# A change to a kernel

A Trainium2 kernel in raw Bass. Each change is traced through the code before it is run; then its result is given, and at the end why.

## The inputs

From the reference program:

~~~python
kernel_name = 'mk_gnn_preln_d4_gnn_r16_48b6d7'
~~~

The reference program's inputs, by name, type and shape:

~~~text
x: float32 [6250, 128]
src: int32 [106250]
dst: int32 [106250]
edge_weight: float32 [106250]
L0_gnn_reaction_features: float32 [3125, 128]
L0_gnn_W: float32 [2, 128, 128]
L0_gnn_att: float32 [2, 256]
L0_gnn_bias: float32 [2, 128]
L0_gnn_gamma: float32 [2, 128]
L0_gnn_beta: float32 [2, 128]
L1_gnn_mW1: float32 [256, 128]
L1_gnn_mb1: float32 [128]
L1_gnn_mW2: float32 [128, 128]
L1_gnn_mb2: float32 [128]
L1_gnn_uW1: float32 [256, 128]
L1_gnn_ub1: float32 [128]
L1_gnn_uW2: float32 [128, 128]
L1_gnn_ub2: float32 [128]
L2_gnn_W_src: float32 [128, 128]
L2_gnn_b_src: float32 [128]
L2_gnn_W_dst: float32 [128, 128]
L2_gnn_b_dst: float32 [128]
L2_gnn_W1a: float32 [128, 128]
L2_gnn_W1b: float32 [128, 128]
L2_gnn_b1: float32 [128]
L2_gnn_W2: float32 [128, 128]
L2_gnn_b2: float32 [128]
L2_gnn_W3: float32 [128, 128]
L2_gnn_b3: float32 [128]
L2_gnn_ln_g: float32 [128]
L2_gnn_ln_b: float32 [128]
L2_gnn_Wg1a: float32 [128, 128]
L2_gnn_Wg1b: float32 [128, 128]
L2_gnn_bg1: float32 [128]
L2_gnn_Wg2: float32 [128, 1]
L2_gnn_bg2: float32 [1]
L2_gnn_W_out: float32 [128, 128]
L2_gnn_b_out: float32 [128]
L3_gnn_W1: float32 [128, 128]
L3_gnn_a_src1: float32 [4, 32]
L3_gnn_a_dst1: float32 [4, 32]
L3_gnn_b1: float32 [128]
L3_gnn_W2: float32 [128, 128]
L3_gnn_a_src2: float32 [4, 32]
L3_gnn_a_dst2: float32 [4, 32]
L3_gnn_b2: float32 [128]
~~~

## The kernel

This version passes the check below. Parts that the changes do not touch are left out, as marked.

~~~python
from collections import namedtuple
from contextlib import ExitStack
import numpy as np
import concourse.bass as bass
from concourse import mybir
F32 = mybir.dt.float32
I32 = mybir.dt.int32
BF16 = mybir.dt.bfloat16
ALU = mybir.AluOpType
ACT = mybir.ActivationFunctionType
AX = mybir.AxisListType
N = 6250
# ... lines 13 to 18 left out
TC = 8
CH = 104
C1 = TC * CH
NP = CH // 2
CW = NB * TC
SLOTS = 32
ONACT = 10
NG = 232
NT = 4 * NG
PIECES = 128 * NT // SLOTS
U = 8
BIG = 1e30
TINY = 1e-37
EPS = 1e-5
TW = 132
GROUPS = [(b, min(4, NB - b)) for b in range(0, NB, 4)]
NGR = len(GROUPS)
NO = NG // 2
UO = 4
TW3 = 142
RAISED = {
    "a": dict(oh=1, pt=1, ot=1, e1=1, e2=1, e3=1, n1=1, xr=1, xt=1, tm=1, m1=1, m2=1, m3=1, m4=1, m5=1,
              m6=1, ns=1, s2=1, p2=1, ex=1, p3=1, r=1, ag=1, xa=1, xb=1),
# ... lines 42 to 55 stand in the diff
CREDIT = 16
SORTED = dict(oh=2 * NP, pt=2 * NP, va=2 * NP, e1=2 * NP, e2=2 * NP, p2=2 * NP, r=2 * NP, ex=2 * NP, ag=2 * NP, xa=2 * NP,
              n1=2, m1=2, m2=2, m3=2, m4=2, xr=2, xt=2, tm=2, e3=2, ns=2, s2=2, xb=2, p3=2)
def raised_before(p):
    at = Signals(*(CREDIT + SORTED.get(n, 0) + sum(TURNS[k] * RAISED[k].get(n, 0) for k in ORDER[:p]) for n in NAMES))
    ring = [sum((128 if k == "e" else 64) * len(range(s, TURNS[k], RING[k])) for k in ORDER[:p] if s < RING[k])
            for s in range(8)]
    return at, ring
def kept_before(p):
    return sum(KEPT[k] * (TURNS[k] // 4) for k in ORDER[:p])
def turn(j, u, lag, n=NG, unroll=U):
    if isinstance(j, int) and not 0 <= j - lag < n:
        return None
    return j - lag, (u - lag) % unroll
def sweep(late, body, n=NG, unroll=U):
    for j in range(n + late):
        body(j, j % unroll)
# ... lines 73 to 75 left out
def build(nc, a, out):
    ctx = ExitStack()
    dram = lambda n, s, d=F32: nc.dram_tensor(n, s, d, kind="Internal").ap()
    sb = lambda n, s, d=F32: ctx.enter_context(nc.sbuf_tensor(n, s, d))
    sem = lambda n: ctx.enter_context(nc.semaphore(n))
    with ctx:
        recd = [dram(f"pieces{o}", (PIECES + 128, 2 * SLOTS)) for o in range(2)]
        tab = {w: dram(f"tab{w}", (NB * 128, w)) for w in (TW, TW3, 128, 256)}
        oht = [dram(f"onehots{o}", (NG, 128, 768)) for o in range(2)]
        bitd = [dram(f"bits{o}", (NG, 15, 512), BF16) for o in range(2)]
# ... lines 86 to 96 left out
        WK = sb("WK", [128, 8704])
        ident = sb("ident", [128, 128])
        iof = sb("iof", [128, 128])
        PS = ctx.enter_context(nc.psum_tensor("PS", [128, 8, 512], F32))
# ... lines 101 to 115 left out
        s_own = {"ve": sem("own_ve"), "po": sem("own_po"), "ac": sem("own_ac")}
# ... lines 117 to 131 left out
        def room(areas, *shape):
            n = int(np.prod(shape))
            area = next(x for x in areas if x[1] + n <= x[0].shape[1])
            v = area[0][:, area[1]:area[1] + n]
            area[1] += n
            names = "abcd"[:len(shape)]
            if len(shape) == 1:
                return v
            return v.rearrange("p (" + " ".join(names) + ") -> p " + " ".join(names),
                               **{names[i]: shape[i] for i in range(1, len(shape))})
        S = Signals(*(sem("p_" + n) for n in NAMES))
        s_ring = [sem(f"ring{r}") for r in range(8)]
        OB = [t[:, 784 * i:784 * i + 784].bitcast(BF16) for t, n in
              ((flat(X[:, :, :]), 8), (flat(ACC[:, :, :]), 8), (flat(H[:, :, :]), 8), (WK[:, 0:1568], 2)) for i in range(n)]
        OB = [v[:, 2 * CW * i:2 * CW * i + 2 * CW] for v in OB for i in range(2)]
        of_x = 16
        assert len(OB) == NP
        OHL = [WK[:, 1568 + 2048 * i:3616 + 2048 * i].rearrange("p (t n) -> p t n", n=128) for i in range(2)]
# ... lines 150 to 152 left out
        nch = [room(tables_area, NB) for _ in range(2)]
        cti, pdi, pli, fri, rwi, lsi, tci = (room(tables_area, NB).bitcast(I32) for _ in range(7))
        pad, cum, base, last_, tch, cut, nz, pkb = (room(tables_area, NB) for _ in range(8))
        first, place, step = (room(tables_area, NB + 1) for _ in range(3))
# ... lines 157 to 159 left out
        srci, dsti, ti = (room(sort_area, C1).bitcast(I32) for _ in range(3))
        tf = room(sort_area, C1)
        words = room(sort_area, 3, C1)
        blkb = [room(sort_area, C1 // 2).bitcast(BF16) for _ in range(2)]
        V = room(sort_area, 2 * CW)
        PROD = [room(sort_area, 16, SLOTS, 2) for _ in range(2)]
        OHH = room(sort_area, 16, SLOTS)
        LT, ZS = room(sort_area, 64).bitcast(BF16), room(sort_area, 104).bitcast(BF16)
# ... lines 168 to 171 left out
        qi, ji, ii = (room(sort_area, 2, 16).bitcast(I32) for _ in range(3))
# ... lines 173 to 175 left out
        gi, gl, go = (WK[:, 1568 + NT * i:1568 + NT * (i + 1)].bitcast(I32) for i in range(3))
# ... lines 177 to 183 left out
        s_mark, s_below, s_pk, s_row, s_rowt, s_rowi = S.oh, S.n1, S.m1, S.m2, S.m3, S.m4
        s_rank, s_v, s_q, s_slot, s_prod, s_ohd, s_oha, s_pm, s_ev = S.pt, S.va, S.e1, S.e2, S.p2, S.r, S.ex, S.ag, S.xa
        s_sc = [sem(f"scattered{o}") for o in range(2)]
        s_rec = [sem("records0"), sem("records1")]
        s_cb, s_cq, s_bq, s_bc, s_bl, s_blr, s_back, s_sorted = S.xr, S.xt, S.tm, S.e3, S.ns, S.s2, S.xb, S.p3
# ... lines 189 to 235 left out
                own(ve, "ve", ve.tensor_scalar(ti, key, 7, None, ALU.arith_shift_right))
                own(ve, "ve", ve.tensor_copy(blkb[o], ti))
                own(ve, "ve", ve.tensor_scalar(ti, key, 127, None, ALU.bitwise_and))
                own(ve, "ve", ve.tensor_copy(tf, ti))
                own(ve, "ve", ve.tensor_copy(words[:, 2 * o, :], oth))
                own(ve, "ve", ve.scalar_tensor_tensor(tf, words[:, 2 * o, :], 128.0, tf, ALU.mult, ALU.add))
                own(ve, "ve", ve.tensor_scalar(words[:, 2 * o, :], tf, 1.0, None, ALU.add))
# ... lines 243 to 247 left out
        def count_pe(pe, o, k):
            pe.wait_ge(s_mark, NP * o + k + 1)
            for c in (2 * k, 2 * k + 1):
                mm = pe.matmul(PS[0:CH, 6, 0:CW], ZS[:, CH - 1 - c:2 * CH - 1 - c], OB[k][:, CW * (c % 2):CW * (c % 2) + CW],
                               start=c == 0, stop=c == CH - 1)
            if k == NP - 1:
                mm.then_inc(s_count, 1)
# ... lines 255 to 264 left out
            own(ve, "ve", ve.tensor_copy(tots.rearrange("p (b t) -> p b t", t=TC), bt(tot)))
            own(ve, "ve", ve.tensor_tensor_scan(sums, mask[0:CH, :], tots, 0.0, ALU.mult, ALU.add))
            ve.tensor_tensor(bt(tsum), sums.rearrange("p (b t) -> p b t", t=TC), bt(tot), ALU.subtract)
            ve.wait_ge(s_below, o + 1)
            own(ve, "ve", ve.tensor_scalar(cti, cnt, 255.0, None, ALU.add))
            own(ve, "ve", ve.tensor_scalar(pdi, cti, 8, 8, ALU.arith_shift_right, ALU.arith_shift_left))
            own(ve, "ve", ve.tensor_copy(pad, pdi))
            own(ve, "ve", ve.tensor_tensor_scan(cum, one49[0:CH, :], pad, 0.0, ALU.mult, ALU.add))
            own(ve, "ve", ve.tensor_tensor(base, cum, pad, ALU.subtract))
            own(ve, "ve", ve.tensor_tensor(pli, base, pre, ALU.add))
            ve.tensor_scalar(rwi, pli, 5, None, ALU.arith_shift_right)
            own(ve, "ve", ve.tensor_scalar(fri, pli, SLOTS - 1, None, ALU.bitwise_and))
            own(ve, "ve", ve.tensor_tensor(last_, n, fri, ALU.add))
            ve.tensor_scalar(nz, n, 0.0, None, ALU.is_gt)
            own(ve, "ve", ve.tensor_scalar(lsi, last_, float(SLOTS - 1), None, ALU.add))
            own(ve, "ve", ve.tensor_scalar(tci, lsi, 5, None, ALU.arith_shift_right))
            own(ve, "ve", ve.tensor_tensor(tch, nz, tci, ALU.mult))
            own(ve, "ve", ve.tensor_tensor_scan(cut, one49[0:CH, :], tch, 0.0, ALU.mult, ALU.add))
            ve.tensor_copy(first[:, NB:NB + 1], cut[:, NB - 1:NB])
            own(ve, "ve", ve.tensor_tensor(first[:, 0:NB], cut, tch, ALU.subtract))
            own(ve, "ve", ve.scalar_tensor_tensor(pkb, first[:, 0:NB], float(SLOTS), fri, ALU.mult, ALU.add))
            ve.tensor_tensor(bt(pk), bt(tsum), pkb.unsqueeze(2).broadcast_to([CH, NB, TC]), ALU.add).then_inc(s_pk, 1)
            own(ve, "ve", ve.tensor_tensor(place[:, 0:NB], rwi, first[:, 0:NB], ALU.subtract))
            ve.tensor_copy(step[:, 0:1], place[:, 0:1])
            own(ve, "ve", ve.tensor_tensor(step[:, 1:NB + 1], place[:, 1:NB + 1], place[:, 0:NB], ALU.subtract))
# ... lines 290 to 293 left out
                own(ve, "ve", ve.tensor_tensor(mb, first.unsqueeze(1).broadcast_to([CH, 64, NB + 1]),
                                               iof[0:CH, 64 * h:64 * h + 64].unsqueeze(2).broadcast_to([CH, 64, NB + 1]), ALU.is_le))
                own(ve, "ve", ve.tensor_tensor(mb, mb, step.unsqueeze(1).broadcast_to([CH, 64, NB + 1]), ALU.mult))
                own(ve, "ve", ve.tensor_reduce(rowf[:, 64 * h:64 * h + 64], mb, AX.X, ALU.add))
# ... lines 298 to 300 left out
        def rank_pe(pe, o, k):
# ... lines 302 to 304 left out
            for c in range(2):
                out_ = PS[:, 2 * (x % 2) + c, 0:CW]
                pe.matmul(out_, LT[:, :], OB[k][:, CW * c:CW * c + CW], start=True, stop=False)
                mm = pe.matmul(out_, ident[0:CH, 2 * k + c:2 * k + c + 1].broadcast_to([CH, 128]), pk, start=False, stop=True)
            mm.then_inc(s_rank, 1)
        def place_pe(pe, o):
# ... lines 311 to 314 left out
            for k in range(NP):
# ... lines 316 to 323 left out
                for t in range(16):
                    mm = pe.matmul(PS[:, 4 + x % 2, 64 * (t // TC):64 * (t // TC) + 64], OHL[x % 2][:, t, :],
                                   PROD[x % 2][:, t, :, :].rearrange("p i w -> p (i w)"), start=t % TC == 0, stop=t % TC == TC - 1)
                mm.then_inc(s_pm, 1)
# ... lines 328 to 343 left out
            own(ve, "ve", ve.tensor_copy(qi[:, r, :], qf[:, r, :]))
            ve.tensor_scalar(ii[:, r, :], qi[:, r, :], SLOTS - 1, None, ALU.bitwise_and)
            own(ve, "ve", ve.tensor_scalar(ji[:, r, :], qi[:, r, :], 5, None, ALU.arith_shift_right))
# ... lines 347 to 349 left out
            own(ve, "ve", ve.tensor_tensor(OHH, iof[:, 0:SLOTS].unsqueeze(1).broadcast_to([128, 16, SLOTS]),
                                           ii[:, r, :].unsqueeze(2).broadcast_to([128, 16, SLOTS]), ALU.is_equal))
# ... lines 352 to 358 left out
        def place_ac(ac):
            for x in range(2 * NP + 1):
# ... lines 361 to 369 left out
                if x >= 1:
# ... lines 371 to 375 left out
                    ac.activation(OUT[y % 4], PS[:, 4 + y % 2, 0:128], ACT.Copy).then_inc(s_ev, 1)
# ... lines 377 to 406 left out
            own(ve, "ve", ve.tensor_scalar(cbi[0:NB, o:o + 1], PS[0:NB, 0, 480 + o:481 + o], 255.0, None, ALU.add))
            own(ve, "ve", ve.tensor_scalar(cbi[0:NB, o:o + 1], cbi[0:NB, o:o + 1], 8, None, ALU.arith_shift_right))
            ve.tensor_copy(cbq[0:NB, o:o + 1], cbi[0:NB, o:o + 1]).then_inc(s_cq, 1)
            ve.wait_ge(s_bq, o + 1)
            own(ve, "ve", ve.tensor_copy(bsq[0:NB, o:o + 1], PS[0:NB, 0, 490 + o:491 + o]))
# ... lines 412 to 414 left out
        def ordered_pe(pe, o):
# ... lines 416 to 418 left out
            for w in range(2):
                for c in range(8):
                    piece = LD[o].rearrange("p (c s w) -> p c s w", c=8, w=2)[:, c, :, w]
                    mm = pe.matmul(PS[:, 4 * o + 2 * w + c // 4, 116 * (c % 4):116 * (c % 4) + 116], piece, ident[0:116, 0:116],
                                   start=True, stop=True)
            mm.then_inc(s_back, 1)
        def ordered_ve(ve, o):
# ... lines 426 to 428 left out
            own(ve, "ve", ve.tensor_scalar(half(gi), named, -1.0, None, ALU.add))
            ve.tensor_copy(half(WGT[:, o, :]), weight)
            ve.tensor_scalar(gl, gi, 127, None, ALU.bitwise_and).then_inc(s_sorted, 1)
            ve.wait_ge(s_sorted, o + 1)
            ve.tensor_tensor(LOW[:, o, :], gl, gi, ALU.min)
            own(ve, "ve", ve.tensor_scalar(go, gi, 7, None, ALU.arith_shift_right))
            own(ve, "ve", ve.scalar_tensor_tensor(gi, go, 0.0, spread, ALU.is_lt, ALU.mult))
            own(ve, "ve", ve.tensor_tensor(IDX[:, o, :], go, gi, ALU.add))
            if o == 1:
                own(ve, "ve", ve.tensor_scalar(IDX[:, 2, :], IDX[:, 1, :], RF - 1, None, ALU.min))
# ... lines 439 to 449 left out
        def stats_ve(ve, T, n):
# ... lines 451 to 457 left out
            ve.tensor_scalar(RSN, MVN[:, :, 1], EPS, None, ALU.add).then_inc(s_var, 1)
            ve.wait_ge(s_rstd, n)
        def stats_po(po, n):
            po.wait_ge(s_var, n)
            po.tensor_tensor(RSN, RSN, PWN, ALU.pow).then_inc(s_rstd, 1)
# ... lines 463 to 470 left out
        def blocks(eng, o, g, n=2):
            _, v = nc.values_load_multi_w_load_instructions(
# ... lines 473 to 494 left out
        s_kd = [sem(f"k_kept{i}") for i in range(4)]
        s_k0 = [sem(f"k_kept0{i}") for i in range(4)]
# ... lines 497 to 503 left out
        def streamed(eng, p, g, r):
            base, n = kept_before(p), KEPT[ORDER[p]]
            eng.wait_ge(s_kd[r % 4], base + n * (g // 4 + 1) if isinstance(g, int) else (g - r % 4) * (n // 4) + (base + n))
        def stream_sp(sp, p, o, ST):
            at, ring = raised_before(p)
# ... lines 509 to 512 left out
            own(ve, "ve", ve.tensor_copy(part(0), whole))
            own(ve, "ve", ve.tensor_tensor(tmp, whole, part(0), ALU.subtract))
            own(ve, "ve", ve.tensor_copy(part(1), tmp))
            own(ve, "ve", ve.tensor_tensor(part(2), tmp, part(1), ALU.subtract))
        def bits_ve(ve):
            own(ve, "ve", ve.tensor_copy(pidi, pidx))
# ... lines 519 to 524 left out
            own(ve, "ve", ve.tensor_scalar(bbi, pidx, 7.0, None, ALU.is_ge))
            own(ve, "ve", ve.tensor_scalar(bsc, bbi, -2.0, 1.0, ALU.mult, ALU.add))
# ... lines 527 to 548 left out
        def k1_sp(sp):
# ... lines 550 to 554 left out
            for i in range(4):
                sp.wait_ge(s_kd[i], kept_before(2))
        def f_sp(sp, p):
            at, ring = raised_before(p)
            for g in range(NG):
                sp.wait_ge(S.ag, at.ag + g - 3)
                sp.dma_start(fST[:, g % 4, :], oht[1][g]).then_inc(s_kd[g % 4], 16)
            for i in range(4):
                sp.wait_ge(s_k0[i], 32 * (NG // 4))
# ... lines 564 to 571 left out
        def a_po(po, p):
            meet(po)
            at, ring = raised_before(p)
# ... lines 575 to 577 left out
        def a_ve(ve, p, l):
            at, ring = raised_before(p)
            def body(j, u):
# ... lines 581 to 589 left out
                if x:
                    gx, rx = x
                    vx = blocks(ve, 0, gx)
                    ve.wait_ge(S.ag, at.ag + gx + 1)
# ... lines 594 to 614 left out
                if f:
                    gf, rf = f
                    ve.tensor_tensor(aOH[:, rf, :, :], io4, low(0, gf), ALU.is_equal).then_inc(S.oh, 1)
                if w:
                    gw, rw = w
                    qw = rw % 2
                    we = WGT[:, 0, four(gw)]
                    ve.wait_ge(S.ex, at.ex + gw + 1)
                    ve.tensor_tensor(aEW[:, qw, :], aEX[:, rw, 0:4], we, ALU.mult).then_inc(S.p3, 1)
                    ve.tensor_copy(aR[:, qw, :, 128], aEX[:, rw, 0:4])
                    ve.scalar_tensor_tensor(aR[:, qw, :, 129], we, -1.0, we, ALU.mult, ALU.max)
# ... lines 626 to 631 left out
                if w:
                    ve.wait_ge(S.p3, at.p3 + gw + 1)
                    ve.tensor_tensor(aR[:, qw, :, 0:128], aG[:, rw, :, 0:128],
                                     aEW[:, qw, :].unsqueeze(2).broadcast_to([128, 4, 128]), ALU.mult).then_inc(S.r, 1)
# ... lines 636 to 665 left out
            own(ve, "ve", ve.tensor_scalar(aVA, LOW[:, 0, :], 0.0, None, ALU.is_ge))
            meet(ve)
            sweep(8, body)
        def a_ac(ac, p):
            at, ring = raised_before(p)
            def body(j, u):
                if f := turn(j, u, 1):
                    g, r = f
                    ac.wait_ge(S.oh, at.oh + g + 1)
                    ac.wait_ge(S.xr, at.xr + g)
                    ac.activation(aN1, aOH[:, r, :, :].rearrange("p k n -> p (k n)"), ACT.Identity, bias=aNB,
                                  scale=BIG).then_inc(S.n1, 1)
                    ac.wait_ge(s_ring[r], landed(g, r, 8, ring[r]))
                    ac.wait_ge(S.xt, at.xt + g - 3)
                    ac.wait_ge(S.n1, at.n1 + g + 1)
                    for k in range(4):
                        i = ac.activation(aXR[:, r % 4, k, :], aN1[:, 128 * k:128 * k + 128], ACT.Identity,
                                          bias=aG[:, r, k, 128:129])
                    i.then_inc(S.xr, 1)
                    ac.wait_ge(S.pt, at.pt + g + 1)
                    ac.wait_ge(S.s2, at.s2 + g - 3)
                    ac.activation(aOT[:, r % 4, :], PS[:, 4, :], ACT.Copy).then_inc(S.ot, 1)
# ... lines 688 to 692 left out
            sweep(5, body)
        def a_pe(pe, p):
            at, ring = raised_before(p)
            def node(g, r, ks):
                for k in ks:
                    mm = pe.matmul(as2[:, k, :], aOT[:, r % 4, 128 * k:128 * k + 128], aY[:, r % 4, k // 2, 1:3],
                                   start=True, stop=True)
                return mm
            def body(j, u):
# ... lines 702 to 707 left out
                if f := turn(j, u, 6):
# ... lines 709 to 711 left out
                    for k in range(4):
                        mm = pe.matmul(aAG(r, k // 2), aOH[:, r, k, :], aR[:, r % 2, k, 0:130], start=k % 2 == 0,
                                       stop=k % 2 == 1)
                    mm.then_inc(S.ag, 1)
                if e:
                    node(*e, (2, 3)).then_inc(S.s2, 1)
                if f := turn(j, u, 0):
                    g, r = f
                    pe.wait_ge(S.oh, at.oh + g + 1)
                    pe.wait_ge(S.ot, at.ot + g)
                    for k in range(4):
                        t = pe.transpose(PS[:, 4, 128 * k:128 * k + 128], aOH[:, r, k, :], ident[:, :])
                    t.then_inc(S.pt, 1)
# ... lines 725 to 732 left out
            sweep(6, body)
        fb = [[WK[:, 0:8704], 0]]
        bG, bOH, bOT, bR = room(fb, 4, 4, TW), room(fb, 8, 4, 128), room(fb, 2, 512), room(fb, 2, 4, 133)
        bE, bLR, bDD, bVA, bEW = (room(fb, 2, 4) for _ in range(5))
        bEX = room(fb, 4, 4)
        fb2 = [[B2[:, 100:NB * 260], 0]]
        bTBt = [room(fb2, 256).bitcast(BF16) for _ in range(4)]
        bTBb = [room(fb2, 256)[0:15, :].bitcast(BF16) for _ in range(4)]
        AGb = lambda r, k: PS[:, 4 + r % 2, 256 * k:256 * k + 129]
        def add_ve(ve, at, o, g, r, AG):
            v = blocks(ve, o, g)
            ve.wait_ge(S.ag, at.ag + g + 1)
# ... lines 745 to 750 left out
        def onehot_ve(ve, at, o, g, r, OH):
            ve.wait_ge(S.ag, at.ag + g - 7)
            ve.tensor_tensor(OH[:, r, :, :], io4, low(o, g), ALU.is_equal).then_inc(S.oh, 1)
        def sum_pe(pe, at, g, r, OH, R, AG, ahead):
            pe.wait_ge(S.r, at.r + g + 1)
            pe.wait_ge(S.xb, at.xb + g + 1 - ahead)
            for k in range(4):
                mm = pe.matmul(AG(r, k // 2), OH[:, r, k, :], R[:, r % 2, k, 0:129], start=k % 2 == 0, stop=k % 2 == 1)
            mm.then_inc(S.ag, 1)
        def turn_pe(pe, at, g, r, OH, bank, ahead):
            pe.wait_ge(S.oh, at.oh + g + 1)
            pe.wait_ge(S.ot, at.ot + g + 1 - ahead)
            for k in range(4):
                t = pe.transpose(PS[:, bank, 128 * k:128 * k + 128], OH[:, r, k, :], ident[:, :])
            t.then_inc(S.pt, 1)
        def turned_ac(ac, at, g, r, OT, bank):
            ac.wait_ge(S.pt, at.pt + g + 1)
            ac.wait_ge(S.sv, at.sv + g - 1)
            ac.activation(OT[:, r % 2, :], PS[:, bank, :], ACT.Copy).then_inc(S.ot, 1)
        def b_po(po, p):
            at, ring = raised_before(p)
            for g in range(NG):
                po.wait_ge(S.r, at.r + g - 3)
                rows_po(po, p, 2, tab[TW], bG, g)
        def b_ve(ve, p):
            at, ring = raised_before(p)
            def body(j, u):
                if f := turn(j, u, 6):
                    add_ve(ve, at, 1, *f, AGb)
                if f := turn(j, u, 4):
# ... lines 781 to 784 left out
                    ve.wait_ge(S.ag, at.ag + g - 1)
                    ve.scalar_tensor_tensor(bR[:, q, :, 128], w2, -1.0, w2, ALU.mult, ALU.max)
                    ve.tensor_tensor(bEW[:, q, :], bEX[:, r % 4, :], w2, ALU.mult).then_inc(S.p3, 1)
                    ve.wait_ge(S.p3, at.p3 + g + 1)
                    ve.tensor_tensor(bR[:, q, :, 0:128], bG[:, r % 4, :, 0:128],
                                     bEW[:, q, :].unsqueeze(2).broadcast_to([128, 4, 128]), ALU.mult).then_inc(S.r, 1)
                if f := turn(j, u, 3):
                    g, r = f
                    q = r % 2
                    ve.wait_ge(s_ring[r % 4], landed(g, r, 4, ring[r % 4]))
                    ve.wait_ge(S.sv, at.sv + g + 1)
# ... lines 796 to 806 left out
                if f := turn(j, u, 0):
                    kept(ve, 1, *f)
                    onehot_ve(ve, at, 1, *f, bOH)
            sweep(6, body)
        def b_ac(ac, p):
            at, ring = raised_before(p)
            def body(j, u):
# ... lines 814 to 818 left out
                if f := turn(j, u, 1):
                    g, r = f
                    kept(ac, 1, g, r)
                    ac.wait_ge(S.pt, at.pt + g + 1)
                    ac.activation(bTBt[r % 4], PS[:, r % 2, :], ACT.Copy).then_inc(s_kt, 1)
                    turned_ac(ac, at, g, r, bOT, r % 2)
                if f := turn(j, u, 2):
                    bits_ac(ac, 1, *f, bTBb, 6, 2)
            sweep(3, body)
        def b_pe(pe, p):
            at, ring = raised_before(p)
            def body(j, u):
                if f := turn(j, u, 2):
                    bits_pe(pe, 1, *f, bTBt, 6, 2)
                if f := turn(j, u, 5):
                    sum_pe(pe, at, *f, bOH, bR, AGb, 2)
                if f := turn(j, u, 2):
                    g, r = f
                    v = blocks(pe, 1, g)
                    pe.wait_ge(S.ot, at.ot + g + 1)
                    pe.wait_ge(S.p2, at.p2 + g - 1)
                    for k in range(4):
                        mm = pe.matmul(PS[:, 2 + r % 2, k:k + 1], bOT[:, r % 2, 128 * k:128 * k + 128],
                                       B2[:, bass.ds(v[k // 2], 1)], start=True, stop=True)
                    mm.then_inc(S.sv, 1)
                if f := turn(j, u, 1):
                    turn_pe(pe, at, *f, bOH, f[1] % 2, 2)
            sweep(5, body)
# ... lines 847 to 850 left out
        def f_po(po, p):
            at, ring = raised_before(p)
            for g in range(NG):
                po.wait_ge(S.r, at.r + g - 3)
                rows_po(po, p, 2, tab[TW], bG, g)
        def f_ve(ve, p):
            at, ring = raised_before(p)
            def body(j, u):
# ... lines 859 to 862 left out
                if f := turn(j, u, 3):
# ... lines 864 to 867 left out
                    ve.wait_ge(S.ag, at.ag + g - 1)
                    ve.scalar_tensor_tensor(bR[:, q, :, 128], w2, -1.0, w2, ALU.mult, ALU.max)
                    ve.tensor_tensor(bEW[:, q, :], bEX[:, r % 4, :], w2, ALU.mult).then_inc(S.p3, 1)
                    ve.wait_ge(S.p3, at.p3 + g + 1)
                    ve.tensor_tensor(bR[:, q, :, 0:128], bG[:, r % 4, :, 0:128],
                                     bEW[:, q, :].unsqueeze(2).broadcast_to([128, 4, 128]), ALU.mult).then_inc(S.r, 1)
                if f := turn(j, u, 2):
                    g, r = f
                    q = r % 2
                    ve.wait_ge(s_ring[r % 4], landed(g, r, 4, ring[r % 4]))
                    ve.wait_ge(S.sv, at.sv + g + 1)
# ... lines 879 to 889 left out
            sweep(5, body)
        def f_ac(ac, p):
            at, ring = raised_before(p)
            def body(j, u):
# ... lines 894 to 900 left out
                if f := turn(j, u, 2):
# ... lines 902 to 904 left out
                    ac.dma_start(oht[0][g], TB[r % 4]).then_inc(s_k0[r % 4], 16)
                    ac.dma_start(bitd[0][g], TBb[r % 4]).then_inc(s_k0[r % 4], 16)
            sweep(2, body)
        def f_pe(pe, p):
            at, ring = raised_before(p)
            def body(j, u):
# ... lines 911 to 914 left out
                if f := turn(j, u, 4):
                    sum_pe(pe, at, f[0], f[1] % 4, fSTo, bR, AGb, 2)
                if f := turn(j, u, 1):
                    g, r = f
                    v = blocks(pe, 1, g)
                    streamed(pe, p, g, r)
                    pe.wait_ge(S.p2, at.p2 + g - 1)
                    for k in range(4):
                        for i in range(3):
                            mm = pe.matmul(PS[:, 2 + r % 2, k:k + 1], fSTt[:, r % 4, 128 * k:128 * k + 128],
                                           BP[:, bass.ds(v[k // 2] * 3 + i, 1)], start=i == 0, stop=i == 2)
                    mm.then_inc(S.sv, 1)
            sweep(4, body)
# ... lines 928 to 933 left out
        def c_po(po, p):
            meet(po)
            at, ring = raised_before(p)
            for g in range(NG):
                po.wait_ge(S.z, at.z + g - 3)
                rows_po(po, p, 0, tab[128], cG, g)
        def c_ve(ve, p):
            at, ring = raised_before(p)
            def body(j, u):
                if f := turn(j, u, 4):
                    add_ve(ve, at, 0, *f, AGb)
                if f := turn(j, u, 2):
                    g, r = f
                    ve.wait_ge(s_ring[r % 4], landed(g, r, 4, ring[r % 4]))
                    ve.wait_ge(S.sv, at.sv + g + 1)
# ... lines 949 to 953 left out
            sweep(4, body)
        def c_ac(ac, p):
            at, ring = raised_before(p)
            def body(j, u):
                if f := turn(j, u, 2):
                    g, r = f
                    ac.wait_ge(S.z, at.z + g + 1)
                    ac.wait_ge(S.ag, at.ag + g - 1)
# ... lines 962 to 964 left out
            sweep(2, body)
        def c_pe(pe, p):
            at, ring = raised_before(p)
            def body(j, u):
                if f := turn(j, u, 3):
                    sum_pe(pe, at, f[0], f[1] % 4, cSTo, cR, AGb, 2)
                if f := turn(j, u, 1):
                    g, r = f
                    v = blocks(pe, 0, g)
                    streamed(pe, p, g, r)
                    pe.wait_ge(S.z, at.z + g - 1)
                    for k in range(4):
                        for i in range(3):
                            mm = pe.matmul(PS[:, 2 + r % 2, 128 * k:128 * k + 128], cSTt[:, r % 4, 128 * k:128 * k + 128],
                                           SQP[:, bass.ds(v[k // 2] * 384 + 128 * i, 128)], start=i == 0, stop=i == 2)
                    mm.then_inc(S.sv, 1)
# ... lines 981 to 990 stand in the diff
        dHG = xf[:, 0:1024].rearrange("p (a b) -> p a b", a=2)
        dGG = xf[:, 1024:2048].rearrange("p (a b) -> p a b", a=2)
        dGP = xf[:, 2048:2560].rearrange("p (k d) -> p k d", d=128)
        dWG = xf[:, 2560:2688]
        by128 = lambda v: v.rearrange("p (k d) -> p k d", d=128)
        AGd = lambda r, k: PS[:, 6, 256 * k:256 * k + 129]
        W2, W3, Wo = WT[:, 0:128], WT[:, 128:256], WT[:, 256:384]
        b3b, gb, bb, bob = (WT[:, 384 + 128 * i:512 + 128 * i] for i in range(4))
        b2c, bg2 = WT[:, 897:898], WT[:, 898:899]
        def d_po(po, p):
# ... lines 1001 to 1019 stand in the diff
                    ve.wait_ge(s_ring[r % 4], landed(g, r, 4, ring[r % 4]))
                    ve.wait_ge(S.sv, at.sv + g + 1)
                    ve.wait_ge(S.h1, at.h1 + g - 1)
                    ve.tensor_tensor(dZ[:, r % 2, :], PS[:, 1:3, :].rearrange("p b d -> p (b d)"),
# ... lines 1024 to 1043 stand in the diff
                    ve.wait_ge(S.gl, at.gl + gl)
                    ve.tensor_tensor(dGP, by128(dGG[:, rl % 2, :]), dWG.unsqueeze(1).broadcast_to([128, 4, 128]),
                                     ALU.mult).then_inc(S.gp, 1)
# ... lines 1047 to 1057 stand in the diff
                    ve.wait_ge(S.th, at.th + gl - 1)
                    ve.tensor_reduce(dGL[:, rl % 2, :], dGP, AX.X, ALU.add).then_inc(S.gl, 1)
# ... lines 1060 to 1079 stand in the diff
                if f := turn(j, u, 6):
                    g, r = f
                    ac.wait_ge(S.gl, at.gl + g + 1)
                    ac.wait_ge(S.r, at.r + g - 1)
                    ac.activation(dTH[:, r % 2, :], dGL[:, r % 2, :], ACT.Tanh, bias=bg2, scale=0.5).then_inc(S.th, 1)
                if f := turn(j, u, 5):
                    g, r = f
                    ac.wait_ge(S.q2, at.q2 + g + 1)
                    ac.wait_ge(S.p3, at.p3 + g)
                    ac.activation(dH2, PS[:, 5, :], ACT.Gelu, bias=b2c).then_inc(S.h2, 1)
                if f := turn(j, u, 4):
                    g, r = f
                    ac.wait_ge(S.zt, at.zt + g + 1)
                    ac.wait_ge(S.p3, at.p3 + g - 1)
                    ac.activation(dHG[:, r % 2, :], PS[:, 3, :], ACT.Gelu)
                    ac.wait_ge(S.gl, at.gl + g - 1)
# ... lines 1096 to 1113 stand in the diff
                if f := turn(j, u, 6):
                    g, r = f
                    pe.wait_ge(S.h2, at.h2 + g + 1)
                    for k in range(4):
# ... lines 1118 to 1127 stand in the diff
                    pe.wait_ge(S.z3, at.z3 + g)
                    pe.matmul(PS[:, 5, :], W2, dHG[:, r % 2, 0:512], start=True, stop=True).then_inc(S.q2, 1)
                if f := turn(j, u, 4):
                    g, r = f
                    pe.wait_ge(S.z, at.z + g + 1)
                    pe.wait_ge(S.h1, at.h1 + g)
                    for k in range(4):
                        t = pe.transpose(PS[:, 3, 128 * k:128 * k + 128], dZ[:, r % 2, 256 * k:256 * k + 128], ident[:, :])
                    t.then_inc(S.zt, 1)
                if f := turn(j, u, 2):
                    g, r = f
                    v = blocks(pe, 0, g)
                    pe.wait_ge(S.ot, at.ot + g + 1)
                    pe.wait_ge(S.z, at.z + g)
                    for k in range(4):
                        mm = pe.matmul(PS[:, 1 + k // 2, 256 * (k % 2):256 * (k % 2) + 256],
                                       dOT[:, r % 2, 128 * k:128 * k + 128], B2[:, bass.ds(v[k // 2] * 256, 256)],
# ... lines 1145 to 1151 stand in the diff
        eEP = WK[:, 6260:6260 + 4 * 464].rearrange("p (h t) -> p h t", h=4)
        eEDT = B2[:, 7370:7370 + NB * 6].bitcast(BF16)
        eSEL = B2[0:27, 9832:10088].bitcast(BF16).rearrange("p (h n) -> p h n", h=4)
        eB9 = B2[:, 7744:7744 + 18 * NO].bitcast(BF16)
        eB9g = eB9.rearrange("p (g h c) -> p g h c", h=4, c=9)
        eSL = B2[:, 7664:7664 + 56].bitcast(BF16).rearrange("p (h c) -> p h c", h=4)
        eONE, eBF, eBB, eBO = B2[:, 10090:10218], B2[:, 10220:10684], B2[:, 10690:11154], B2[:, 11160:11624]
        eEQ, eSFT = eBF, B2[:, 11630:12654]
        fe = [[hf, 0], [B2[:, 400:7358], 0], [B2[:, 10090:NB * 260], 0], [WK[:, 0:2048], 0]]
# ... lines 1161 to 1176 left out
        def came(eng, g, r, ring):
            eng.wait_ge(s_ring[r], ring[r] + 128 * (g // 4 + 1) if isinstance(g, int) else (g - r) * 32 + (ring[r] + 128))
        def e_po(po, p, o):
            at, ring = raised_before(p)
# ... lines 1181 to 1191 left out
        def e_sp(sp, p, o):
            at, ring = raised_before(p)
            for g in range(NO):
                sp.wait_ge(S.ag, at.ag + g - 3)
                sp.dma_start(eST[:, g % 4, :, :], oht[o][2 * g:2 * g + 2].rearrange("g p c -> p g c")).then_inc(s_kd[g % 4], 16)
                sp.dma_start(eET[12:27, g % 4, :].rearrange("p (g c) -> p g c", g=2),
                             bitd[o][2 * g:2 * g + 2].rearrange("g p c -> p g c")).then_inc(s_kd[g % 4], 16)
        def e_ve(ve, p, o):
            at, ring = raised_before(p)
# ... lines 1201 to 1215 left out
            def body(j, u):
# ... lines 1217 to 1221 left out
                if x:
                    gx, rx = x
                    vx = blocks(ve, o, gx, 4)
                    ve.wait_ge(S.ag, at.ag + gx + 1)
# ... lines 1226 to 1244 left out
                if e:
                    ve.wait_ge(S.e3, at.e3 + ge + 1)
                    ve.tensor_tensor(eE, eLR, eS2[:, :, 1, :], ALU.subtract).then_inc(S.p3, 1)
                if m:
                    peak(gm, 2)
                if e:
                    ve.wait_ge(S.p3, at.p3 + ge + 1)
# ... lines 1252 to 1281 left out
                if e:
                    R4 = lambda t: t.rearrange("p k (h c) -> p k h c", c=33)
                    ve.wait_ge(S.ex, at.ex + ge + 1)
                    ve.wait_ge(S.ag, at.ag + ge - 1)
# ... lines 1286 to 1289 left out
            sweep(4, body, NO, UO)
        def e_ac(ac, p, o, d):
            at, ring = raised_before(p)
            def body(j, u):
                if f := turn(j, u, 0, NO, UO):
                    g, r = f
                    ac.wait_ge(S.pt, at.pt + g + 1)
                    ac.wait_ge(S.xt, at.xt + 4 * g - 12)
                    ac.activation(eET[0:12, r, :], PS[0:12, 4, :].bitcast(BF16), ACT.Copy).then_inc(S.ot, 1)
                if f := turn(j, u, 2, NO, UO):
# ... lines 1300 to 1305 left out
                    ac.wait_ge(S.ag, at.ag + g - 1)
                    for k in range(6):
                        for h in range(4):
                            i = ac.activation(eR[:, q, k, 33 * h:33 * h + 33], eG[:, r, k, 33 * h:33 * h + 33], ACT.Copy,
# ... lines 1310 to 1313 left out
            sweep(2, body, NO, UO)
        def e_pe(pe, p, o, d):
            at, ring = raised_before(p)
            def spread(g, r, s):
                b, i = 2 * (s % 2), s // 2
                pe.wait_ge(S.tm, at.tm + 4 * g + s - 1)
                for h in range(2):
                    mm = pe.matmul(PS[:, b + h, :], eSEL[:, b + h, :], eET[:, r, 512 * i:512 * i + 512], start=True, stop=True)
                mm.then_inc(S.xt, 1)
            def body(j, u):
                if f := turn(j, u, 2, NO, UO):
# ... lines 1325 to 1328 left out
                    for k in range(8):
# ... lines 1330 to 1332 left out
                        mm = pe.matmul(es2[:, k, 1, :, :].rearrange("p s h -> p (s h)"), w,
                                       eY3[:, r % 2, k // 2, :, :].rearrange("p s h -> p (s h)"), start=True, stop=True)
                    mm.then_inc(S.s2, 1)
                if f := turn(j, u, 1, NO, UO):
                    spread(*f, 2)
                if f := turn(j, u, 0, NO, UO):
                    g, r = f
                    came(pe, g, r, ring)
                    pe.wait_ge(S.ot, at.ot + g)
                    for k in range(8):
                        t = pe.transpose(PS[0:12, 4, 64 * k:64 * k + 64].bitcast(BF16), eGb[:, r, k, 272:284], identb)
                    t.then_inc(S.pt, 1)
                if f := turn(j, u, 1, NO, UO):
                    spread(*f, 3)
                if f := turn(j, u, 3, NO, UO):
# ... lines 1348 to 1351 left out
                    for k in range(8):
                        mm = pe.matmul(eAG(k // 2), eSTo[:, r, k // 4, 128 * (k % 4):128 * (k % 4) + 128], eR[:, r % 2, k, 0:132], start=k % 2 == 0,
                                       stop=k % 2 == 1)
                    mm.then_inc(S.ag, 1)
                if f := turn(j, u, 0, NO, UO):
                    g, r = f
                    streamed(pe, p, g, r)
                    pe.wait_ge(S.ot, at.ot + g + 1)
# ... lines 1360 to 1362 left out
            sweep(3, body, NO, UO)
# ... lines 1364 to 1369 left out
        def slim(bank, n):
            return by128(PS[:, bank, 0:128 * n])
        def times(pe, outs, n, terms):
            for k in range(n):
                for i, (HT, w) in enumerate(terms):
                    mm = pe.matmul(outs[:, k, :], HT[:, 128 * k:128 * k + 128], w, start=i == 0, stop=i == len(terms) - 1)
            return mm
# ... lines 1377 to 1434 left out
        def l0_ac(ac, l):
            ac.wait_ge(s_wt, l + 1)
            ac.activation(W0t, PS[:, 7, 0:128], ACT.Copy).then_inc(s_wtc, 1)
            z = N0 * l
            for t in range(N0):
# ... lines 1440 to 1443 left out
                ac.activation(wk512(t % 2)[:, 0:128 * n], PS[:, t % 2, 0:128 * n], ACT.Copy).then_inc(s_ht, 1)
# ... lines 1445 to 1472 left out
            own(ve, "ve", ve.tensor_scalar(S1, ACC[:, :, 128], TINY, None, ALU.max))
            own(ve, "ve", ve.reciprocal(S1, S1))
            own(ve, "ve", ve.tensor_tensor(S3, SF[:, :, 0], SF[:, :, 1], ALU.add))
            own(ve, "ve", ve.scalar_tensor_tensor(NV[:, :, 5], S3, 0.2, S3, ALU.mult, ALU.max))
            own(ve, "ve", ve.tensor_scalar(S2, NV[:, :, 6], TINY, None, ALU.max))
            own(ve, "ve", ve.reciprocal(S2, S2))
            own(ve, "ve", ve.tensor_scalar(S3, NV[:, :, 6], 0.0, None, ALU.is_gt))
            own(ve, "ve", ve.tensor_tensor(S2, S2, S3, ALU.mult))
            own(ve, "ve", ve.tensor_tensor(S2, S2, S1, ALU.mult))
# ... lines 1482 to 1561 left out
        def l1_ac(ac):
            for t in range(NGR + 1):
                if f := staged(t, 0):
# ... lines 1565 to 1568 left out
                    ac.activation(wk512(i % 2)[:, 0:128 * n], PS[:, i % 2, 0:128 * n], ACT.Copy).then_inc(s_ht1, 1)
                if f := staged(t, 1):
# ... lines 1571 to 1574 left out
                    ac.activation(TS1[i % 4][:, 0:n, :], wide(2 + 2 * (i % 2), n, 256)[:, :, 0:128],
                                  ACT.Copy).then_inc(s_ta1, 1)
# ... lines 1577 to 1742 left out
        def l2_ac(ac):
            for i in range(2):
                ac.wait_ge(s_ft, i + 1)
                ac.activation(tmp[i], PS[:, 7 - 5 * i, 0:128], ACT.Copy).then_inc(s_ftc, 1)
            for i, (b0, n) in enumerate(GROUPS):
# ... lines 1748 to 1750 left out
                ac.activation(HT2[i % 2][:, 0:128 * n], PS[:, i % 2, 0:128 * n], ACT.Copy).then_inc(s_ht2, 1)
# ... lines 1752 to 1776 left out
        def v_ve(ve):
            for t in range(NGR + 2):
# ... lines 1779 to 1787 left out
                if f := staged(t, 2):
                    i, b0, n = f
                    Y = by128(vY[i % 2])[:, 0:n, :]
# ... lines 1791 to 1796 left out
        def v_pe(pe):
            for t in range(NGR + 1):
                if f := staged(t, 0):
# ... lines 1800 to 1803 left out
                    turn4(pe, i % 2, lambda k: by128(vS[i % 2])[:, k, :], n).then_inc(s_vt, 1)
# ... lines 1805 to 1810 left out
        def v_ac(ac):
            for i, (b0, n) in enumerate(GROUPS):
# ... lines 1813 to 1815 left out
                ac.activation(vH[i % 2][:, 0:128 * n], PS[:, i % 2, 0:128 * n], ACT.Copy).then_inc(s_vh, 1)
# ... lines 1817 to 1846 left out
        def l3_pe(pe, d):
# ... lines 1848 to 1879 left out
            for c in range(8):
                mm = pe.matmul(PS[:, c, 0:464], eSFT[0:NB, 128 * c:128 * c + 128], eBO[0:NB, :], start=True, stop=True)
            mm.then_inc(s_qm, 1)
        def l3_ac(ac, d):
            ac.wait_ge(s_g3t, d + 1)
            ac.activation(W3t, PS[:, 7, 0:128], ACT.Copy).then_inc(s_g3c, 1)
            z = NGR * d
            for i, (b0, n) in enumerate(GROUPS):
# ... lines 1888 to 1890 left out
                ac.activation(wk512(i % 2)[:, 0:128 * n], PS[:, i % 2, 0:128 * n], ACT.Copy).then_inc(s_ht3, 1)
            ac.wait_ge(s_qt, 4 + d + 1)
            ac.activation(eSFT[0:NB, :], PS[0:NB, 2:4, :].rearrange("p b c -> p (b c)"), ACT.Copy).then_inc(s_qf, 1)
            ac.wait_ge(s_qm, 2 + d + 1)
            for h in range(4):
                last = ac.activation(eEP[:, h, :], PS[:, h, 0:464], ACT.Copy)
# ... lines 1897 to 1975 left out
        def _(po):
# ... lines 1977 to 2005 left out
        def _(ve):
# ... lines 2007 to 2054 left out
        def _(ac):
# ... lines 2056 to 2087 left out
        def _(pe):
# ... lines 2089 to 2126 left out
        def _(sp):
# ... lines 2128 to 2141 left out
                else:
                    f_sp(sp, 3)
                meet(sp)
                meet(sp)
            l1_sp(sp)
            meet(sp)
            meet(sp)
            stream_sp(sp, 4, 0, cST)
            meet(sp)
# ... lines 2151 to 2156 stand in the diff
            for d in range(2):
                l3_sp(sp, d)
                meet(sp)
                e_sp(sp, 6 + d, d)
                meet(sp)
                if d == 0:
                    l3_back_sp(sp)
                meet(sp)
            store_sp(sp)
# ... lines 2166 to 2178 left out
~~~

## The check

Each version is built for the chip and then run in the instruction-level simulator with its race detector on. The run must end, and the outputs must be finite and agree with the reference within bounds. A version can fail by a data race, a semaphore race, a deadlock, NaN or inf, wrong values, a read of memory that it has not written, or a refusal by the build. The simulator fills memory that was never written with NaN and refuses most reads of bytes that still belong to an earlier tile.

## Change 1, to the kernel above

~~~diff
--- before.py
+++ after.py
@@ -42,14 +42,14 @@
     "b": dict(oh=1, pt=1, ot=1, sv=1, e1=1, e2=1, e3=1, va=1, p2=1, ex=1, p3=1, r=1, ag=1, xa=1, xb=1),
     "f": dict(sv=1, e1=1, e2=1, e3=1, va=1, p2=1, ex=1, p3=1, r=1, ag=1, xa=1, xb=1),
     "c": dict(sv=1, z=1, r=1, ag=1, xa=1, xb=1),
-    "d": dict(oh=1, pt=1, ot=1, sv=1, z=1, zt=1, h1=1, mm=1, h2=1, p3=1, gp=1, gl=1, th=1, z3=1, bn=1, mv=1,
+    "d": dict(ot=1, sv=1, z=1, zt=1, h1=1, mm=1, h2=1, p3=1, gp=1, gl=1, th=1, z3=1, bn=1, mv=1,
               q2=1, rs=1, gw=1, nm=1, r=1, ag=1, xa=1, xb=1),
     "e": dict(pt=1, ot=1, z=1, xt=4, tm=4, m1=1, m2=1, m3=1, m4=1, m5=1, m6=1, xa=1, ns=1, s2=1, e1=1, e2=1, e3=1, p3=1,
               p2=1, ex=1, r=2, ag=1, xc=4, xb=4),
 }
 ORDER = "abafcdee"
 TURNS = {"a": NG, "b": NG, "f": NG, "c": NG, "d": NG, "e": NO}
-KEPT = {"a": 0, "b": 48, "f": 16, "c": 16, "d": 0, "e": 32}
+KEPT = {"a": 0, "b": 48, "f": 16, "c": 16, "d": 16, "e": 32}
 RING = {"a": 8, "b": 4, "f": 4, "c": 4, "d": 4, "e": 4}
 NAMES = sorted({n for k in RAISED.values() for n in k})
 Signals = namedtuple("Signals", NAMES)
@@ -981,10 +981,13 @@
             meet(pe)
             sweep(3, body)
         fd = [[WK[:, 0:8704], 0]]
-        dOH, dOT, dR, dH2, dZ3 = room(fd, 8, 4, 128), room(fd, 2, 512), room(fd, 2, 4, 133), room(fd, 512), room(fd, 2, 512)
-        dBN, dMV = room(fd, 2, 4, 6), room(fd, 2, 4, 2)
-        dVE, dRS, dTH, dGW, dGT, dNM, dGL = (room(fd, 2, 4) for _ in range(7))
-        dPW = room(fd, 4)
+        dSTt = [room(fd, 256).bitcast(BF16) for _ in range(4)]
+        dSTo = room(fd, 4, 4, 128)
+        dOT, dR, dH2, dZ3 = room(fd, 2, 512), room(fd, 2, 4, 133), room(fd, 512), room(fd, 3, 512)
+        dBN, dMV = room(fd, 2, 4, 6), room(fd, 4, 4, 2)
+        dTH, dGW, dNM, dGL = (room(fd, 2, 4) for _ in range(4))
+        dVE, dRS, dGT = (room(fd, 4, 4) for _ in range(3))
+        dPW = room(fd, 2, 4)
         hf, xf = flat(H[:, :, :]), flat(X[:, :, :])
         dG = hf[:, 0:4096].rearrange("p (r k d) -> p r k d", r=4, k=4)
         dZ = hf[:, 4096:6144].rearrange("p (a b) -> p a b", a=2)
@@ -1001,19 +1004,20 @@
             at, ring = raised_before(p)
             meet(po)
             for j in range(NG + 6):
-                if j >= 6:
-                    g = j - 6
+                g = j - 6
+                if g % 2 == 1 and g > 0:
                     po.wait_ge(S.mv, at.mv + g + 1)
-                    po.wait_ge(S.r, at.r + g - 1)
-                    po.tensor_tensor(dRS[:, g % 2, :], dVE[:, g % 2, :], dPW, ALU.pow).then_inc(S.rs, 1)
+                    po.wait_ge(S.r, at.r + g - 3)
+                    h = g % 4 - 1
+                    po.tensor_tensor(dRS[:, h:h + 2, :], dVE[:, h:h + 2, :], dPW, ALU.pow).then_inc(S.rs, 2)
                 if j < NG:
                     po.wait_ge(S.z, at.z + j - 3)
                     rows_po(po, p, 0, tab[256], dG, j)
         def d_ve(ve, p):
             at, ring = raised_before(p)
             def body(j, u):
-                z, w, l, f = turn(j, u, 6), turn(j, u, 7), turn(j, u, 5), turn(j, u, 0)
-                if x := turn(j, u, 9):
+                z, w, l = turn(j, u, 6), turn(j, u, 8), turn(j, u, 5)
+                if x := turn(j, u, 10):
                     add_ve(ve, at, 0, *x, AGd)
                 if x := turn(j, u, 3):
                     g, r = x
@@ -1024,20 +1028,20 @@
                                      dG[:, r % 4, :, :].rearrange("p k d -> p (k d)"), ALU.add).then_inc(S.z, 1)
                 if z:
                     gz, rz = z
-                    qz = rz % 2
+                    qz, vz, sz = rz % 2, rz % 4, gz % 3
                     ve.wait_ge(S.p3, at.p3 + gz + 1)
-                    ve.wait_ge(S.rs, at.rs + gz - 1)
-                    ve.wait_ge(S.r, at.r + gz - 1)
-                    ve.tensor_tensor(by128(dZ3[:, qz, :]), by128(PS[:, 5, :]),
+                    ve.wait_ge(S.rs, at.rs + gz - 3)
+                    ve.wait_ge(S.r, at.r + gz - 2)
+                    ve.tensor_tensor(by128(dZ3[:, sz, :]), by128(PS[:, 5, :]),
                                      b3b.unsqueeze(1).broadcast_to([128, 4, 128]), ALU.add).then_inc(S.z3, 1)
                 if w:
                     gw, rw = w
-                    qw = rw % 2
-                    ve.wait_ge(S.rs, at.rs + gw + 1)
+                    qw, vw = rw % 2, rw % 4
+                    ve.wait_ge(S.rs, at.rs + gw - gw % 2 + 2)
                     ve.wait_ge(S.ag, at.ag + gw - 1)
                     ve.wait_ge(S.r, at.r + gw - 1)
-                    ve.tensor_copy(dR[:, qw, :, 128], dGT[:, qw, :])
-                    ve.tensor_tensor(dGW[:, qw, :], dGT[:, qw, :], dRS[:, qw, :], ALU.mult).then_inc(S.gw, 1)
+                    ve.tensor_copy(dR[:, qw, :, 128], dGT[:, vw, :])
+                    ve.tensor_tensor(dGW[:, qw, :], dGT[:, vw, :], dRS[:, vw, :], ALU.mult).then_inc(S.gw, 1)
                 if l:
                     gl, rl = l
                     ve.wait_ge(S.h1, at.h1 + gl + 1)
@@ -1047,11 +1051,11 @@
                 if z:
                     ve.wait_ge(S.z3, at.z3 + gz + 1)
                     for k in range(4):
-                        i = ve.bn_stats(dBN[:, qz, k, :], dZ3[:, qz, 128 * k:128 * k + 128])
+                        i = ve.bn_stats(dBN[:, qz, k, :], dZ3[:, sz, 128 * k:128 * k + 128])
                     i.then_inc(S.bn, 1)
                 if w:
                     ve.wait_ge(S.gw, at.gw + gw + 1)
-                    ve.scalar_tensor_tensor(dNM[:, qw, :], dMV[:, qw, :, 0], -1.0, dGW[:, qw, :], ALU.mult,
+                    ve.scalar_tensor_tensor(dNM[:, qw, :], dMV[:, vw, :, 0], -1.0, dGW[:, qw, :], ALU.mult,
                                             ALU.mult).then_inc(S.nm, 1)
                 if l:
                     ve.wait_ge(S.gp, at.gp + gl + 1)
@@ -1060,20 +1064,18 @@
                 if z:
                     ve.wait_ge(S.bn, at.bn + gz + 1)
                     ve.wait_ge(S.th, at.th + gz + 1)
-                    ve.tensor_scalar(dGT[:, qz, :], dTH[:, qz, :], 0.5, 0.5, ALU.mult, ALU.add)
+                    ve.tensor_scalar(dGT[:, vz, :], dTH[:, qz, :], 0.5, 0.5, ALU.mult, ALU.add)
                     for k in range(4):
-                        i = ve.bn_aggr(dMV[:, qz, k, :], dBN[:, qz, k, :])
+                        i = ve.bn_aggr(dMV[:, vz, k, :], dBN[:, qz, k, :])
                     i.then_inc(S.mm, 1)
                 if z:
                     ve.wait_ge(S.mm, at.mm + gz + 1)
-                    ve.tensor_scalar(dVE[:, qz, :], dMV[:, qz, :, 1], EPS, None, ALU.add).then_inc(S.mv, 1)
-                if f:
-                    onehot_ve(ve, at, 0, *f, dOH)
+                    ve.tensor_scalar(dVE[:, vz, :], dMV[:, vz, :, 1], EPS, None, ALU.add).then_inc(S.mv, 1)
             for i in range(NGR - 4, NGR):
                 stored(ve, 3, i)
             ve.memset(dPW, -0.5)
             meet(ve)
-            sweep(9, body)
+            sweep(10, body)
         def d_ac(ac, p):
             at, ring = raised_before(p)
             def body(j, u):
@@ -1096,18 +1098,32 @@
                     ac.activation(by128(dGG[:, r % 2, :]), dZ[:, r % 2, :].rearrange("p (k d) -> p k d", d=256)[:, :, 128:256],
                                   ACT.Gelu).then_inc(S.h1, 1)
                 if f := turn(j, u, 1):
-                    turned_ac(ac, at, *f, dOT, 0)
-                if f := turn(j, u, 7):
+                    g, r = f
+                    streamed(ac, p, g, r)
+                    ac.wait_ge(S.sv, at.sv + g - 1)
+                    ac.activation(dOT[:, r % 2, :], dSTt[r % 4], ACT.Copy).then_inc(S.ot, 1)
+                if f := turn(j, u, 8):
                     g, r = f
                     q = r % 2
                     ac.wait_ge(S.nm, at.nm + g + 1)
                     ac.wait_ge(S.ag, at.ag + g - 1)
                     for k in range(4):
-                        i = ac.activation(dR[:, q, k, 0:128], dZ3[:, q, 128 * k:128 * k + 128], ACT.Identity,
+                        i = ac.activation(dR[:, q, k, 0:128], dZ3[:, g % 3, 128 * k:128 * k + 128], ACT.Identity,
                                           bias=dNM[:, q, k:k + 1], scale=dGW[:, q, k:k + 1])
                     i.then_inc(S.r, 1)
             meet(ac)
-            sweep(7, body)
+            sweep(8, body)
+        def d_sp(sp, p):
+            at, ring = raised_before(p)
+            for j in range(NG + 6):
+                if j < NG:
+                    sp.wait_ge(S.ot, at.ot + j - 3)
+                    sp.dma_start(dSTt[j % 4], oht[0][j, :, 0:256].bitcast(BF16)).then_inc(s_kd[j % 4], 16)
+                if j >= 6:
+                    g = j - 6
+                    sp.wait_ge(S.ag, at.ag + g - 3)
+                    sp.dma_start(dSTo[:, g % 4, :, :].rearrange("p k n -> p (k n)"), oht[0][g, :, 256:768]).then_inc(
+                        s_k0[g % 4], 16)
         def d_pe(pe, p):
             at, ring = raised_before(p)
             def body(j, u):
@@ -1118,10 +1134,10 @@
                         mm = pe.matmul(PS[:, 5, 128 * k:128 * k + 128], dH2[:, 128 * k:128 * k + 128], W3, start=True,
                                        stop=True)
                     mm.then_inc(S.p3, 1)
-                if f := turn(j, u, 1):
-                    turn_pe(pe, at, *f, dOH, 0, 1)
-                if f := turn(j, u, 8):
-                    sum_pe(pe, at, *f, dOH, dR, AGd, 1)
+                if f := turn(j, u, 9):
+                    g, r = f
+                    pe.wait_ge(s_k0[r % 4], 32 * (NG // 4) + 16 * (g // 4 + 1))
+                    sum_pe(pe, at, g, r % 4, dSTo, dR, AGd, 1)
                 if f := turn(j, u, 5):
                     g, r = f
                     pe.wait_ge(S.h1, at.h1 + g + 1)
@@ -1145,7 +1161,7 @@
                                        start=True, stop=True)
                     mm.then_inc(S.sv, 1)
             meet(pe)
-            sweep(8, body)
+            sweep(9, body)
         eMX = WK[:, 2048:2048 + 36 * (NO + 1)]
         eMXg = eMX.rearrange("p (g h c) -> p g h c", h=4, c=9)
         eM2 = eMXg[:, :, :, 1:9].rearrange("p g h (i w) -> p g h i w", w=2)
@@ -2151,6 +2167,7 @@
             meet(sp)
             l2_sp(sp)
             meet(sp)
+            d_sp(sp, 5)
             meet(sp)
             v_sp(sp)
             meet(sp)
~~~

### Trace

**Step 1. Hunks in order.**
- Tables: `oh`, `pt` leave `RAISED["d"]`; `KEPT["d"]` goes 0 to 16, which shifts `s_kd` bases.
- WK carve for d: `dSTt`, `dSTo` replace `dOH`; `dZ3` has 3 slots; `dMV`, `dVE`, `dRS`, `dGT` have 4; `dPW` is [2,4].
- `d_po`: one `pow` for two groups, `S.rs` by 2.
- `d_ve`: w from lag 7 to 8, x from 9 to 10, new slots `vz`, `sz`, `vw`; waits on `rs`, `r` moved; one-hot build removed; sweep 10.
- `d_ac`: `dOT` is now copied from `dSTt` after `streamed`; normalising from lag 7 to 8; sweep 8.
- `d_sp`: new, loads `oht[0]` with `s_kd` and `s_k0`.
- `d_pe`: transposes removed, sum from lag 8 to 9, waits on `s_k0`; sweep 9.
- sp block: `d_sp(sp, 5)` between two meets.

**Step 2. Counts of the tables.** Do the removed `oh`/`pt` leave waiters behind? In d the waiters were `turn_pe` (`S.oh`), `turned_ac` (`S.pt`) and `onehot_ve`; all three calls are gone. `S.ot` is still raised once per group, by the new copy. `rs` rises 2 for each odd g up to 231, so 232 in all, which matches `rs=1` times NG. For `s_kd`, d adds 16 on slot j%4, 58 times, which is `KEPT` 16 times 58. Phase e's base therefore agrees.

**Step 3. Space.** In fp32 words: 1024 + 2048 + 1024 + 1064 + 512 + 1536 = 7208, then 48 + 32 + 32 + 48 + 8 gives 7376 of 8704. `dSTt` slots are 256 words seen as 512 bf16; the source `oht[0][j, :, 0:256].bitcast(BF16)` is also 512 wide, and 256:768 gives 512 fp32 for `dSTo`. Both DMAs keep their dtype, so they suit the SP queue.

**Step 4. Streams.** Can two DMAs on one semaphore mix their increments? The Trainium skill's DMA page warns that two in flight on one semaphore may satisfy a wait early. Load j waits `S.ot >= at.ot + j - 3`, so copy j-4 is complete, and that copy waited for its own load through `streamed`. For j=4: one copy done, slot 0 free, previous 16 landed. For `s_k0`, load g=4 waits `ag >= at.ag + 1`, and sum 0 had waited for 32·58 + 16. The f phase left exactly 32·58, which `f_sp` waits for. g=231 asks for 32·58 + 16·58, the final total. Both streams hold.

Order inside `d_sp`: at j=9 it wants `ot` count 6, then for g=3 `ag` count 0. At j=10, g=4 wants `ag` count 1, from pe trip 9. Copy 6 runs at ac trip 7, sum 0 at pe trip 9, which needs load g=0, issued at j=6. `dSTt` loads up to 10 precede that wait; pe trip 9 needs `dOT` of group 7 only. No cycle arises there.

**Step 5. `d_po`.** g=-5 has g%2 equal to 1, but `g > 0` excludes it. At j=7, g=1: waits `mv` count 2 and `r` count -2, h=0, slots 0:2. g=3 gives h=2. The previous readers of `dRS[0:2]` when g=5 are groups 0 and 1; `r >= at.r + 2` covers them. Shapes are [128,2,4] for all three operands.

**Step 6. `d_ve` slots.** `dZ3[gz % 3]` at gz=3 overwrites group 0, read by ac for `r`; the wait is `r >= at.r + 1`, which closes the reuse. `dVE` at gz=4 wants `rs` count 1, so the pair 0,1 is finished. For w, gw=0 at trip 8 wants `rs` count 2; po raises it after `mv` of group 1, from ve trip 7. `dR[qw]` waits `ag >= gw - 1`, group gw-2 summed. These are consistent with lag 8. `dGT` has 4 slots, and its reader runs on ve two trips after its writer.

**Step 7. `d_ac` within one trip.** The printed order of the body is: lag 6 (tanh), lag 5, lag 4, lag 1, then lag 8. The tanh block is outside the diff and still reads
`ac.wait_ge(S.gl, at.gl + g + 1)` and `ac.wait_ge(S.r, at.r + g - 1)`.
Is the `S.r` wait still met, now that its increment moved one trip later? In d, the only `.then_inc(S.r, 1)` is the last block of `d_ac` itself.
- Before: at trip 8 tanh has g=2 and wants `r` count 1. Normalising had lag 7, so group 0 was done in trip 7. The wait had no slack.
- After, trip 6: g=0 wants count -1. Trip 7: g=1 wants count 0. Both pass.
- After, trip 8: g=2 wants `at.r + 1`. Normalising of group 0 belongs to trip 8, and `if f := turn(j, u, 8)` stands after tanh in the same body. Count is 0.

**Step 8. Can anything else lift `S.r`?** `at.r` includes CREDIT, SORTED and the turns of the earlier phases, so the phase starts at exactly `at.r` if the totals are exact. All those terms are in the base; ve, po and pe only wait on `S.r` in d. The change alters no earlier term for `r`. The wait is on ac's own stream, which is FIFO, so the later activation cannot overtake it. No schedule helps.

**Step 9. Consequence.** ac stops at trip 8 before tanh 2. ve trip 8, gz=2, needs `S.th >= at.th + 3` and stops in the third z part; it has already raised `nm` for group 0, but ac never reaches the block that uses it. pe trip 9 wants `r` count 1 for sum 0 and stops. po and sp follow. Everything waits on ac, which waits on itself.

**Step 10. Remaining place.** `sum_pe(..., 1)` at lag 9 wants `xb` count g; for g=1, trip 10, `add_ve` of group 0 is ve trip 10, its first block, and needs only `ag` count 1. That spacing was shifted consistently. The tanh wait alone was left at the old distance.

**Step 11. Weighing.** Buffer sizes, stream counts and slot reuse close. The unchanged `ac.wait_ge(S.r, at.r + g - 1)` demands group 0's normalising before tanh of group 2, while lag 8 puts it later in the same in-order stream. This is certain on every schedule, and no earlier race or refusal appears in the printed lines. The forecast is a hang in phase d at ac trip 8.

Verdict before the run: it deadlocks (chance of passing: 3 in 100).

### Result

The version deadlocked.

~~~text
DeadlockException: Deadlock detected!
simulate(): machine quiescent with 28 timeline(s) still parked — deadlock:
  core 0 I-149468: parked on SemWait { wait: SyncWait { sync_type: semaphore, id: 132, ant_name: Some("p_r"), wait_mode: sem_ge_imm, wait_value: Some(1281), wait_reg: None }, receive_overhead_ns: 8 }
  core 0 I-16303: parked on SemWait { wait: SyncWait { sync_type: semaphore, id: 122, ant_name: Some("p_mv"), wait_mode: sem_ge_imm, wait_value: Some(20), wait_reg: None }, receive_overhead_ns: 8 }
  core 0 I-215675: parked on SemWait { wait: SyncWait { sync_type: semaphore, id: 114, ant_name: Some("p_h2"), wait_mode: sem_ge_imm, wait_value: Some(20), wait_reg: None }, receive_overhead_ns: 29 }
  core 0 I-250128: parked on SemWait { wait: SyncWait { sync_type: semaphore, id: 104, ant_name: Some("p_ag"), wait_mode: sem_ge_imm, wait_value: Some(1281), wait_reg: None }, receive_overhead_ns: 0 }
  core 0 I-99521: parked on SemWait { wait: SyncWait { sync_type: semaphore, id: 136, ant_name: Some("p_th"), wait_mode: sem_ge_imm, wait_value: Some(19), wait_reg: None }, receive_overhead_ns: 7 }
[cut]
~~~

## Trying a fix

Steps 7 to 9 found it: `p_r` 1281 is `at.r` 1280 plus 1, tanh for g=2. `p_th` 19 is ve at gz=2, `p_h2` 20 pe at g=3, `p_mv` 20 po's second pair. `dTH` reuse needs only ve's `dGT` read, which `S.mv` follows.

~~~diff
--- before.py
+++ after.py
@@ -1083,5 +1083,5 @@
                     g, r = f
                     ac.wait_ge(S.gl, at.gl + g + 1)
-                    ac.wait_ge(S.r, at.r + g - 1)
+                    ac.wait_ge(S.mv, at.mv + g - 1)
                     ac.activation(dTH[:, r % 2, :], dGL[:, r % 2, :], ACT.Tanh, bias=bg2, scale=0.5).then_inc(S.th, 1)
                 if f := turn(j, u, 5):
~~~

Tanh g now needs `mv` for group g-2, raised in ve trip g+4, two trips before ac trip g+6. That increment follows the `dGT` read of the same `dTH` slot, so reuse stays guarded. Counts and space are unchanged. The other printed waits on `S.r` fit lag 8. What remains is a fault the hang hid, such as a left-out use of a moved WK area or an unseen store layout in `oht`. Chance of passing: 88 in 100.

The patched version passed the check.

The run confirms that phase d now ends and the outputs agree; the patched version was not run on a chip. The patch cures the fault: the wait names work that frees the `dTH` slot. `S.mv` is raised one instruction after the `bn_aggr` calls, slightly later than the read of `dTH` requires. Lag 8, the paired `pow` and the streamed loads all stay, and no other printed wait needs mending.

## Why change 1 failed

In an in-order stream, a wait must not count an increment that stands behind it. Lag 8 put the one for group g-2 in the same trip as tanh g, after the wait.

Before the change the same wait stood, and lag 7 put that increment one trip earlier. The wait protected `dTH` through the chain from the read of `dTH`, in the instruction that writes `dGT`, to the normalising.

A chip would hang too: by the code the increment sits behind the wait in one stream, and the Trainium skill's PSUM page calls the ScalarE queue strict FIFO. Not run on a chip.

The trace in hindsight. The forecast was right. Steps 7 and 8 decided it.

Step 9 is false on PE: "pe trip 9 wants `r` count 1 for sum 0 and stops". The lag 6 block comes first in that trip and waits on `S.h2` for group 3; the sum is never reached.

Step 2 is false in listing `onehot_ve` among "the waiters" on `oh`/`pt`: it waits on `S.ag` and raises `S.oh`.

The patched version settles the doubts on space, stream counts and slot reuse in steps 3 to 6 for the simulator only.

To carry over. When a block in a software-pipelined loop moves to a later lag, recount every wait on the semaphore it raises, unchanged lines included, and first those that stand earlier in the same engine's body.
